# A change to a kernel

A Trainium2 kernel in Tile for eight cores. Each change is traced through the code before it is run; then its result is given, and at the end why.

## The inputs

From the reference program:

~~~python
kernel_name = 'mk_macaron_d1_jaxref_r4_f2dfef'
~~~

The reference program's inputs, by name, type and shape, before any split over the cores:

~~~text
L0_attn_x: bfloat16 [8, 512, 256]
L0_attn_Wq: bfloat16 [256, 1024]
L0_attn_Wk: bfloat16 [256, 1024]
L0_attn_Wv: bfloat16 [256, 1024]
L0_attn_W_pre_th: bfloat16 [16, 16]
L0_attn_W_post_th: bfloat16 [16, 16]
L0_attn_mem_k: bfloat16 [16, 4, 64]
L0_attn_mem_v: bfloat16 [16, 4, 64]
L0_attn_head_scale_params: bfloat16 [1, 16, 1, 1]
L0_attn_Wg: bfloat16 [256, 1024]
L0_attn_bg: bfloat16 [1024]
L0_attn_Wo: bfloat16 [1024, 256]
L0_ffn_cn_w1: bfloat16 [256, 256]
L0_ffn_cn_b1: bfloat16 [256]
L0_ffn_cn_w2: bfloat16 [256, 128]
L0_ffn_cn_b2: bfloat16 [128]
L0_ffn_cn_w3: bfloat16 [128, 64]
L0_ffn_cn_b3: bfloat16 [64]
L0_ffn_cn_w4: bfloat16 [64, 1]
L0_ffn_cn_b4: bfloat16 [1]
L0_ffn_gc_w1: bfloat16 [256, 128]
L0_ffn_gc_b1: bfloat16 [128]
L0_ffn_gc_w2: bfloat16 [128, 64]
L0_ffn_gc_b2: bfloat16 [64]
L0_ffn_gc_w3: bfloat16 [64, 1]
L0_ffn_gc_b3: bfloat16 [1]
L0_ffn_adaptive_range: bfloat16 [1]
~~~

## The kernel

This version passes the check below. Lines that stand in the diff are not repeated here, as marked.

~~~python
# ... lines 1 to 4 stand in the diff
BF = mybir.dt.bfloat16
ALU = mybir.AluOpType
AF = mybir.ActivationFunctionType
AX = mybir.AxisListType
H, DH, N, D, NM, KEEP = 16, 64, 512, 256, 4, 64
NG = N // 8
TILES = [(0, 15), (15, 31), (31, 47), (47, 64)]
NCH = [1, 2, 3, 4]
BATCH = [(0, 7), (7, 15), (15, 23), (23, 31), (31, 39), (39, 47), (47, 55), (55, 64)]
TB = [(0, 1), (2, 3), (4, 5), (6, 7)]
WB = [128, 128, 256, 256, 384, 384, 512, 528]
# ... lines 16 to 21 stand in the diff
    lo, hi = -8.0, 8.0
    for _ in range(80):
        m = 0.5 * (lo + hi)
        if 0.5 * math.erfc(-m / math.sqrt(2)) < p:
            lo = m
        else:
            hi = m
    return lo
def input_shard_spec():
# ... lines 31 to 76 stand in the diff
            tc.psum_pool(name="ps", bufs=2) as pp:
        def ps(tag, shape=(128, 512), dt=F32, bufs=None):
            return pp.tile(list(shape), dt, tag=tag, name="ps_" + tag, bufs=bufs or {"a": 2, "b": 2, "n": 2, "c": 1, "d": 1}[tag])
# ... lines 80 to 103 stand in the diff
        w3 = load([128, 64], Fi("cn_w3")[:, :], "w3")
        w4 = load([64, 1], Fi("cn_w4")[:, :], "w4")
        gw1 = load([128, 2, 128], Fi("gc_w1").rearrange("(k p) n -> p k n", p=128), "gw1")
        gw2 = load([128, 64], Fi("gc_w2")[:, :], "gw2")
# ... lines 108 to 121 stand in the diff
        V.tensor_scalar_mul(hb4[:], bia[:, 4:5], 0.5)
        hg3 = cp.tile([128, 1], F32, name="hg3")
        V.tensor_scalar_mul(hg3[:], gb3[:], 0.5)
        w4r = cp.tile([64, 128], BF, name="w4r")
        V.tensor_copy(w4r[:], w4[:].to_broadcast([64, 128]))
        gw3r = cp.tile([64, 128], BF, name="gw3r")
        V.tensor_copy(gw3r[:], gw3[:].to_broadcast([64, 128]))
        wall = at.tile([128, 4, 2, 1024], BF, name="wall", tag="mT")
        wq, wkk, wv, wg = [wall[:, i] for i in range(4)]
# ... lines 131 to 136 stand in the diff
        memv = load([4, 16, 64], A("mem_v").rearrange("h j d -> j h d"), "memv", G)
        bg = load([128, 8], A("bg").rearrange("(m p) -> p m", p=128), "bg", G)
# ... lines 139 to 164 stand in the diff
                wsq = cp.tile([16, 16], F32, name="wsq")
# ... lines 166 to 179 stand in the diff
            return b
        sigr = cp.tile([128, 1], F32, name="sigr")
# ... lines 182 to 188 stand in the diff
            for t in range(4):
                V.bn_stats(st[:, t, :], src[:, t, :])
# ... lines 191 to 198 stand in the diff
            for kc in range(2):
# ... lines 200 to 213 stand in the diff
            c1 = wk.tile([128, 1], BF, name="c1", bufs=1)
            S.activation(c1[:], p[:], AF.Gelu, bias=bf32[:, 6:7])
            p = ps("b", (64, 1))
            T.matmul(p[:], lhsT=gw2[:], rhs=c1[:], start=True, stop=True)
            c2 = wk.tile([64, 1], BF, name="c2", bufs=1)
            S.activation(c2[:], p[:], AF.Gelu, bias=bf32[0:64, 7:8])
            p = ps("b", (128, 1))
            T.matmul(p[:], lhsT=gw3r[:], rhs=c2[:], start=True, stop=True)
            thg = wk.tile([128, 1], F32, name="thg", bufs=1)
            S.activation(thg[:], p[:], AF.Tanh, bias=hg3[:], scale=0.5)
            al = wk.tile([128, 1], F32, name="al", bufs=1)
            V.tensor_scalar(out=al[:], in0=sgn, scalar1=bf32[:, 5:6], scalar2=0.3, op0=ALU.mult, op1=ALU.mult)
            be = wk.tile([128, 1], F32, name="be", bufs=1)
            V.tensor_scalar(out=be[:], in0=thg[:], scalar1=bf32[:, 5:6], scalar2=0.7, op0=ALU.mult, op1=ALU.mult)
            V.scalar_tensor_tensor(out=be[:], in0=be[:], scalar=0.1, in1=sgn, op0=ALU.add, op1=ALU.mult)
            HW = 256
            for cyc in range(3):
                for hh in range(2):
                    sl = slice(hh * HW, (hh + 1) * HW)
                    g1 = wk.tile([128, 2, HW], BF, name="g1")
                    for mo in range(2):
                        p = ps("a", (128, HW))
                        for k in range(2):
                            T.matmul(p[:], lhsT=w1[:, k, mo * 128:(mo + 1) * 128], rhs=st[:, k, sl], start=k == 0, stop=k == 1)
                        S.activation(g1[:, mo, :], p[:], AF.Gelu, bias=bf32[:, mo:mo + 1])
                    p = ps("b", (128, HW))
                    for k in range(2):
                        T.matmul(p[:], lhsT=w2[:, k, :], rhs=g1[:, k, :], start=k == 0, stop=k == 1)
                    g2 = wk.tile([128, HW], BF, name="g2")
                    S.activation(g2[:], p[:], AF.Gelu, bias=bf32[:, 2:3])
                    p = ps("c", (64, HW))
                    T.matmul(p[:], lhsT=w3[:], rhs=g2[:], start=True, stop=True)
                    g3 = wk.tile([64, HW], BF, name="g3")
                    S.activation(g3[:], p[:], AF.Gelu, bias=bf32[0:64, 3:4])
                    p = ps("d", (128, HW))
                    T.matmul(p[:], lhsT=w4r[:], rhs=g3[:], start=True, stop=True)
                    th = wk.tile([128, HW], BF, name="th")
                    S.activation(th[:], p[:], AF.Tanh, bias=hb4[:], scale=0.5)
                    cs = wk.tile([128, HW], BF, name="cs")
                    V.tensor_scalar(out=cs[:], in0=th[:], scalar1=al[:], scalar2=be[:], op0=ALU.mult, op1=ALU.add)
                    u = wk.tile([128, HW], BF, name="u")
                    w = wk.tile([128, HW], BF, name="w")
                    V.tensor_tensor(out=u[:], in0=cs[:], in1=st[:, 1, sl], op=ALU.mult)
                    V.tensor_tensor(out=w[:], in0=cs[:], in1=st[:, 0, sl], op=ALU.mult)
                    V.tensor_tensor(out=st[:, 0, sl], in0=st[:, 0, sl], in1=u[:], op=ALU.add)
                    V.tensor_tensor(out=st[:, 1, sl], in0=st[:, 1, sl], in1=w[:], op=ALU.subtract)
            for t in range(4):
                p = ps("a", (128, 256), BF)
                for k in range(2):
                    T.transpose(p[:, k * 128:(k + 1) * 128], st[:, k, t * 128:(t + 1) * 128], ident[:])
                V.scalar_tensor_tensor(out=dst[:, t, :], in0=p[:], scalar=0.5, in1=src[:, t, :], op0=ALU.mult, op1=ALU.add)
        x1 = cp.tile([128, 4, D], F32, name="x1")
# ... lines 266 to 272 stand in the diff
        V.tensor_tensor(out=msq[:], in0=memk[:], in1=memk[:], op=ALU.mult)
# ... lines 274 to 284 stand in the diff
        mp = ps("b", (128, 64))
        T.matmul(mp[:], lhsT=mkn[:].rearrange("k p d -> k (p d)"), rhs=ident[0:64, 0:64], start=True, stop=True)
# ... lines 287 to 329 stand in the diff
            for hf in range(2):
                p = ps("a")
                for k in range(2):
                    T.matmul(p[0:rows, :], lhsT=hT[:, k, 128 * c:128 * c + rows], rhs=wv[:, k, hf * 512:(hf + 1) * 512],
                             start=k == 0, stop=(k == 1 and c > 0))
# ... lines 335 to 362 stand in the diff
            e = et[b]
            for gi in range(g0, g1):
                L = 8 * gi + 12
                raw = wk.tile([128, 528], BF, name="raw", bufs=3)
                segs = [(0, min(L, 512))] + ([(512, L)] if L > 512 else [])
                for (a, c_) in segs:
                    p = ps("a")
                    for s_ in range(2):
                        for c in range(4):
                            T.matmul(p[32 * c:32 * c + 32, 0:c_ - a], lhsT=qblk[:, 2 * c + s_, gi, :], rhs=kT[:, 2 * c + s_, a:c_],
                                     start=s_ == 0, stop=s_ == 1, tile_position=(0, 32 * c))
                    S.mul(raw[:, a:c_], p[:, 0:c_ - a], rq[:, gi:gi + 1])
                for (a, c_) in segs:
                    p = ps("b")
# ... lines 377 to 383 stand in the diff
            lc = [LC(g) for g in range(g0, g1)]
            p = ps("n", (128, 9, 16))
            nc16 = max(lc) // 16
            for c in range(nc16):
                f = min(i for i in range(n) if lc[i] > 16 * c)
                T.matmul(p[:, f:n, :], lhsT=ident[:], rhs=src[:, f:n, 16 * c:16 * c + 16], start=c == 0, stop=c == nc16 - 1, skip_group_check=True)
            return p
        def select(b):
# ... lines 392 to 431 stand in the diff
            if g0 == 7:
                V.tensor_tensor(out=cur[:, 0:1, 0], in0=cur[:, 0:1, 0], in1=keepm, op=ALU.mult)
                V.copy_predicated(okall[:, 7:8], kinv[:], one1[:])
            for gi in range(g0, g1):
                w = LC(gi)
                V.tensor_scalar(out=mk[:, gi - g0, 0:w], in0=e[:, gi - g0, 0:w], scalar1=cur[:, gi - g0, 0:1], scalar2=None, op0=ALU.is_ge)
                G.tensor_tensor(out=e[:, gi - g0, 0:w], in0=mk[:, gi - g0, 0:w], in1=e[:, gi - g0, 0:w], op=ALU.mult)
        def post(b, t, mT, mT5):
            g0, g1 = BATCH[b]
            n = g1 - g0
            e = et[b]
            p = rowsum(e, b)
            z = wk.tile([128, 9], F32, name="z")
            V.reduce_sum(z[:, 0:n], p[:, 0:n, :], axis=AX.X)
            V.reciprocal(z[:, 0:n], z[:, 0:n])
            wz = wk.tile([128, 9, 128], BF, name="wz")
            for j in range(n):
                V.tensor_scalar_mul(wz[:, j, :], bpost[:].rearrange("k h i -> k (h i)"), z[:, j:j + 1])
            nch = NCH[t] + (1 if b == 7 else 0)
            off = g0 - TILES[t][0]
            for c in range(nch):
                rows = 128 if c < 4 else 4
                grp = list(range(n)) if c < 4 else [n - 1]
                for b0 in range(0, len(grp), 4):
                    sub = grp[b0:b0 + 4]
                    k = len(sub)
                    p = ps("c")
                    for j, li in enumerate(sub):
                        T.matmul(p[0:rows, j * 128:(j + 1) * 128], lhsT=e[:, li, 128 * c:128 * c + rows], rhs=wz[:, li, :], start=True, stop=True)
                    i_ = (off + sub[0]) * 8
                    dst = mT5[:].unsqueeze(1) if c == 4 else mT[:, c, :, i_:i_ + 8 * k].rearrange("j h (g i) -> j g h i", i=8)
                    S.copy(dst, p[0:rows, 0:128 * k].rearrange("j (g h i) -> j g h i", g=k, i=8))
        def av(t, mT, mT5):
            i0, i1 = 8 * TILES[t][0], 8 * TILES[t][1]
            ni = i1 - i0
            for m in range(8):
                p = ps("d", (128, 136))
                for p_ in range(2):
                    h = 2 * m + p_
                    for c in range(NCH[t]):
                        T.matmul(p[64 * p_:64 * p_ + 64, 0:ni], lhsT=vs[:, c, h * 64:(h + 1) * 64], rhs=mT[:, c, h, 0:ni],
                                 start=c == 0, stop=c == NCH[t] - 1 and t < 3, tile_position=(0, 64 * p_), skip_group_check=True)
                    if t == 3:
# ... lines 475 to 485 stand in the diff
                post(b, t, mT, mT5)
            av(t, mT, mT5)
        x2 = x1
        for t in range(4):
            p = ps("a", (128, 256))
            for m in range(8):
                T.matmul(p[:], lhsT=gate[:, m, t * 128:(t + 1) * 128], rhs=wo[:, m, :], start=m == 0, stop=m == 7)
            V.tensor_tensor(out=x2[:, t, :], in0=p[:], in1=x1[:, t, :], op=ALU.add)
        atc.__exit__(None, None, None)
        mine = cp.tile([128, 4 * D], BF, name="mine")
        ffn(x2, mine[:].rearrange("p (t d) -> p t d", t=4), "f2")
        lpc = tc.sbuf_pool(name="late", bufs=1)
        lp = lpc.__enter__()
        every = lp.tile([128, 8, 4 * D], BF, name="every")
        with tc.collective(replica_groups=[list(range(8))], shared_outs=[every[:]], sems=1) as cc:
            (recv,) = cc.sems
            cc.remote_dma_broadcast_einops(every[:], mine[:], remote_sem=recv, repeat="R p f -> S p R f")
            cc.wait_inc(recv, 16, acquire=[every[:]])
        for r in range(8):
            (SY if r % 2 else S).dma_start(out=out[r].rearrange("(t p) d -> p t d", p=128), in_=every[:, r, :].rearrange("p (t d) -> p t d", t=4))
        lpc.__exit__(None, None, None)
~~~

## The check

Each version is built for the chip and then run in the instruction-level simulator with its race detector on. The run must end, and the outputs must be finite and agree with the reference within bounds. A version can fail by a data race, a semaphore race, a deadlock, NaN or inf, wrong values, a read of memory that it has not written, or a refusal by the build. The simulator fills memory that was never written with NaN and refuses most reads of bytes that still belong to an earlier tile. Tile gives a tile its slot at its first write; tiles of one tag take their slots in the order in which the code first writes them, while other ready work may be reordered; a deadlock over slots is found when the kernel is built.

## Change 1, to the kernel above

~~~diff
--- before.py
+++ after.py
@@ -1,4 +1,5 @@
 import math
+import ml_dtypes
 import numpy as np
 from concourse import mybir
 F32 = mybir.dt.float32
@@ -16,6 +17,7 @@
 AIM = 59.5
 NPASS = 5
 U8 = mybir.dt.uint8
+U32 = mybir.dt.uint32
 def LC(gi):
     return (8 * gi + 12 + 15) // 16 * 16
 def _ndtri(p):
@@ -31,46 +33,45 @@
     return {"L0_attn_x": (("core_a", "core_b", "hbm"), None, None)}
 def _consts():
     p = np.arange(128)
-    ident = np.eye(128)
     d8 = (p[:, None] % 8 == np.arange(8)[None]).astype(float)
     tri = (np.arange(8)[None] <= p[:, None] % 8).astype(float)
     sel = np.zeros((128, 8, 16))
     for m in range(8):
         sel[:64, m, 2 * m] = 1
         sel[64:, m, 2 * m + 1] = 1
-    selT = np.zeros((128, 8, 128))
-    spread = np.zeros((128, 8, 128))
+    mats = np.concatenate([np.eye(128), d8, tri, sel.reshape(128, -1)], 1).astype(ml_dtypes.bfloat16)
+    selT = np.zeros((16, 8, 128))
+    spread = np.zeros((16, 8, 128))
     for m in range(8):
         selT[2 * m, m, :64] = 1
         selT[2 * m + 1, m, 64:] = 1
     for g in range(16):
         for i in range(8):
             spread[g, i, g * 8 + i] = 1
+    rows16 = np.concatenate([selT.reshape(16, -1), spread.reshape(16, -1)], 1).astype(np.float32)
     sgn = np.where(p < 64, 1.0, -1.0)[:, None]
     zt = np.zeros((128, NG))
     sl = np.ones((128, NG))
-    kidx = np.zeros((128, NG, 8))
+    lch = np.zeros((128, NG))
     for gi in range(NG):
-        kidx[:, gi, :] = (LC(gi) - 64 + np.arange(1, 9))[None]
+        lch[:, gi] = LC(gi) / 2
         for i8 in range(8):
             n = 8 * gi + i8 + 5
             z = _ndtri(1 - AIM / n) if n > 64 else -1.5
             zt[i8::8, gi] = z
             sl[i8::8, gi] = n * math.exp(-z * z / 2) / math.sqrt(2 * math.pi)
     keep = (56 + p[:, None] % 8 + 5 > 64).astype(float)
-    parts = [ident, d8, tri, sel.reshape(128, -1), selT.reshape(128, -1), spread.reshape(128, -1), sgn, zt, sl, keep,
-             kidx.reshape(128, -1)]
-    offs, o = [], 0
-    for a in parts:
-        offs.append((o, a.shape[1]))
-        o += a.shape[1]
-    return np.ascontiguousarray(np.concatenate(parts, 1).astype(np.float32)), offs
+    k8 = np.broadcast_to(63.0 - np.arange(8)[None], (128, 8))
+    parts = [sgn, zt, sl, keep, k8, lch]
+    return mats, rows16, np.ascontiguousarray(np.concatenate(parts, 1).astype(np.float32))
 def kernel(tc, ins, outs):
     nc = tc.nc
     out = outs[0]
     V, S, G, T, SY = nc.vector, nc.scalar, nc.gpsimd, nc.tensor, nc.sync
-    carr, coffs = _consts()
-    cdram = nc.inline_tensor(carr, name="kconsts")
+    mats, rows16, vecs = _consts()
+    mats_d = nc.inline_tensor(mats, name="kmats")
+    rows_d = nc.inline_tensor(rows16, name="krows")
+    vecs_d = nc.inline_tensor(vecs, name="kvecs")
     A = lambda n: ins["L0_attn_" + n]
     Fi = lambda n: ins["L0_ffn_" + n]
     with tc.sbuf_pool(name="const", bufs=1) as cp, tc.sbuf_pool(name="work", bufs=2) as wk, \
@@ -80,24 +81,21 @@
         atc = tc.sbuf_pool(name="att", bufs=1)
         at = atc.__enter__()
         xb = cp.tile([128, 4, D], BF, name="xb")
-        S.preload_act_table_set("natural_log_exp_and_others")
         SY.dma_start(out=xb[:], in_=A("x")[0].rearrange("(t p) d -> p t d", p=128))
-        ct = cp.tile([128, carr.shape[1]], F32, name="ct")
-        SY.dma_start(out=ct[:], in_=cdram[:, :])
-        cv = [ct[:, o:o + n] for o, n in coffs]
-        ident_f, d8, tri = cv[0], cv[1], cv[2]
-        selT = cv[4].rearrange("p (m q) -> p m q", m=8)
-        spread = cv[5].rearrange("p (m q) -> p m q", m=8)
-        sgn = cv[6]
-        ident = cp.tile([128, 128], BF, name="ident")
-        V.tensor_copy(ident[:], ident_f)
-        selb = cp.tile([128, 8, 16], BF, name="selb")
-        V.tensor_copy(selb[:], cv[3].rearrange("p (m q) -> p m q", m=8))
-        trib = cp.tile([128, 8], BF, name="trib")
-        V.tensor_copy(trib[:], tri)
+        cm = cp.tile([128, mats.shape[1]], BF, name="cm")
+        S.dma_start(out=cm[:], in_=mats_d[:, :])
+        cvt = cp.tile([128, vecs.shape[1]], F32, name="cvt")
+        SY.dma_start(out=cvt[:], in_=vecs_d[:, :])
+        ident, d8, trib = cm[:, 0:128], cm[:, 128:136], cm[:, 136:144]
+        selb = cm[:, 144:272].rearrange("p (m q) -> p m q", m=8)
+        sgn, zt, sl_, keepm, k8, lch = cvt[:, 0:1], cvt[:, 1:65], cvt[:, 65:129], cvt[:, 129:130], cvt[:, 130:138], cvt[:, 138:202]
+        onesm = cp.tile([128, 1], BF, name="onesm")
+        V.memset(onesm[:], 1.0 / N)
+        mhalf = cp.tile([128, 4], F32, name="mhalf")
+        V.memset(mhalf[:], -0.5)
         def load(shape, src, name, eng=None, dt=BF):
             t = (at if name in ("wq", "wkk", "wv", "wg", "wo") else cp).tile(list(shape), dt, name=name)
-            (eng or S).dma_start(out=t[:], in_=src)
+            (eng or SY).dma_start(out=t[:], in_=src)
             return t
         w1 = load([128, 2, 256], Fi("cn_w1").rearrange("(k p) n -> p k n", p=128), "w1")
         w2 = load([128, 2, 128], Fi("cn_w2").rearrange("(k p) n -> p k n", p=128), "w2")
@@ -108,14 +106,14 @@
         gw3 = load([64, 1], Fi("gc_w3")[:, :], "gw3")
         bia = cp.tile([128, 8], BF, name="bia")
         V.memset(bia[:], 0.0)
-        G.dma_start(out=bia[:, 0:2], in_=Fi("cn_b1").rearrange("(k p) -> p k", p=128))
-        G.dma_start(out=bia[:, 2:3], in_=Fi("cn_b2").rearrange("(p k) -> p k", k=1))
-        G.dma_start(out=bia[0:64, 3:4], in_=Fi("cn_b3").rearrange("(p k) -> p k", k=1))
-        G.dma_start(out=bia[:, 4:5], in_=Fi("cn_b4").rearrange("(p k) -> p k", p=1).to_broadcast([128, 1]))
-        G.dma_start(out=bia[:, 5:6], in_=Fi("adaptive_range").rearrange("(p k) -> p k", p=1).to_broadcast([128, 1]))
-        G.dma_start(out=bia[:, 6:7], in_=Fi("gc_b1").rearrange("(p k) -> p k", k=1))
-        G.dma_start(out=bia[0:64, 7:8], in_=Fi("gc_b2").rearrange("(p k) -> p k", k=1))
-        gb3 = load([128, 1], Fi("gc_b3").rearrange("(p k) -> p k", p=1).to_broadcast([128, 1]), "gb3", G)
+        S.dma_start(out=bia[:, 0:2], in_=Fi("cn_b1").rearrange("(k p) -> p k", p=128))
+        S.dma_start(out=bia[:, 2:3], in_=Fi("cn_b2").rearrange("(p k) -> p k", k=1))
+        S.dma_start(out=bia[0:64, 3:4], in_=Fi("cn_b3").rearrange("(p k) -> p k", k=1))
+        S.dma_start(out=bia[:, 4:5], in_=Fi("cn_b4").rearrange("(p k) -> p k", p=1).to_broadcast([128, 1]))
+        S.dma_start(out=bia[:, 5:6], in_=Fi("adaptive_range").rearrange("(p k) -> p k", p=1).to_broadcast([128, 1]))
+        S.dma_start(out=bia[:, 6:7], in_=Fi("gc_b1").rearrange("(p k) -> p k", k=1))
+        S.dma_start(out=bia[0:64, 7:8], in_=Fi("gc_b2").rearrange("(p k) -> p k", k=1))
+        gb3 = load([128, 1], Fi("gc_b3").rearrange("(p k) -> p k", p=1).to_broadcast([128, 1]), "gb3", S)
         bf32 = cp.tile([128, 8], F32, name="bf32")
         V.tensor_copy(bf32[:], bia[:])
         hb4 = cp.tile([128, 1], F32, name="hb4")
@@ -131,6 +129,11 @@
         for i, n in enumerate(("Wq", "Wk", "Wv", "Wg")):
             SY.dma_start(out=wall[:, i], in_=A(n).rearrange("(k p) n -> p k n", p=128))
         wo = load([128, 8, 256], A("Wo").rearrange("(m p) n -> p m n", p=128), "wo", SY)
+        cr = at.tile([16, 2, 8, 128], F32, name="cr")
+        SY.dma_start(out=cr[:].rearrange("p a m q -> p (a m q)"), in_=rows_d[:, :])
+        selT = at.tile([16, 8, 128], BF, name="selT")
+        G.tensor_copy(selT[:], cr[:, 0])
+        spread = cr[:, 1]
         wpre = load([16, 16], A("W_pre_th")[:, :], "wpre", G)
         wpost = load([16, 16], A("W_post_th")[:, :], "wpost", G)
         memk = load([64, 64], A("mem_k").rearrange("h j d -> (h j) d"), "memk", G)
@@ -139,26 +142,26 @@
         hsc = load([128, 8], A("head_scale_params").rearrange("a (m p) b c -> (a b c) p m", p=2)[0:1, 0, :].to_broadcast([128, 8]), "hsc", G)
         G.dma_start(out=hsc[64:128, :], in_=A("head_scale_params").rearrange("a (m p) b c -> (a b c) p m", p=2)[0:1, 1, :].to_broadcast([64, 8]))
         nbg = cp.tile([128, 8], F32, name="nbg")
-        V.tensor_scalar_mul(nbg[:], bg[:], -1.0)
+        V.tensor_scalar_mul(nbg[:], bg[:], 0.5)
         hscf = cp.tile([128, 8], F32, name="hscf")
-        V.tensor_copy(hscf[:], hsc[:])
+        V.tensor_scalar_mul(hscf[:], hsc[:], 0.5)
         qblk = at.tile([128, 8, NG, 32], BF, name="qblk")
         G.memset(qblk[:], 0.0)
         et = []
         for b, (g0, g1) in enumerate(BATCH):
             e = at.tile([128, g1 - g0, WB[b]], BF, name="et%d" % b)
-            G.memset(e[:], 0.0)
+            lo_ = 8 * g0 + 12
+            G.memset(e[:, :, lo_:WB[b]], 0.0)
             et.append(e)
-        kidx = cv[10].rearrange("p (g k) -> p g k", k=8)
         kinv = cp.tile([128, 1], U8, name="kinv")
-        V.tensor_scalar(out=kinv[:], in0=cv[9], scalar1=0.5, scalar2=None, op0=ALU.is_lt)
+        V.tensor_scalar(out=kinv[:], in0=keepm, scalar1=0.5, scalar2=None, op0=ALU.is_lt)
         one1 = cp.tile([128, 1], F32, name="one1")
         V.memset(one1[:], 1.0)
         def blk(w, name):
-            wx = cp.tile([16, 16, 8], F32, name=name + "x")
+            wx = cp.tile([16, 16, 8], BF, name=name + "x")
             V.tensor_copy(wx[:], w[:].unsqueeze(2).to_broadcast([16, 16, 8]))
             p = ps("a", (128, 16))
-            T.matmul(p[:], lhsT=wx[:].rearrange("k g i -> k (g i)"), rhs=ident_f[0:16, 0:16], start=True, stop=True)
+            T.matmul(p[:], lhsT=wx[:].rearrange("k g i -> k (g i)"), rhs=ident[0:16, 0:16], start=True, stop=True)
             s = cp.tile([128, 16], F32, name=name + "s")
             V.tensor_copy(s[:], p[:])
             if name == "bpre":
@@ -166,14 +169,12 @@
                 V.tensor_tensor(out=wsq[:], in0=w[:], in1=w[:], op=ALU.mult)
                 ssr = cp.tile([16, 1], F32, name="ssr")
                 V.reduce_sum(ssr[:], wsq[:], axis=AX.X)
-                idx8 = cp.tile([16, 16, 8], F32, name="idx8")
-                V.tensor_copy(idx8[:], ident_f[0:16, 0:16].unsqueeze(2).to_broadcast([16, 16, 8]))
                 p2 = ps("b", (128, 1))
-                T.matmul(p2[:], lhsT=idx8[:].rearrange("k g i -> k (g i)"), rhs=ssr[:], start=True, stop=True)
+                for i in range(8):
+                    T.matmul(p2[:], lhsT=spread[:, i, :], rhs=ssr[:], start=i == 0, stop=i == 7)
                 V.tensor_scalar(out=sigr[:], in0=p2[:], scalar1=1.5625, scalar2=1e-12, op0=ALU.mult, op1=ALU.add)
-                S.activation(sigr[:], sigr[:], AF.Ln)
-                S.activation(rsig[:], sigr[:], AF.Exp, scale=-0.5)
-                S.activation(sigr[:], sigr[:], AF.Exp, scale=0.5)
+                G.tensor_tensor(out=rsig[:], in0=sigr[:], in1=mhalf[:, 0:1], op=ALU.pow)
+                V.tensor_tensor(out=sigr[:], in0=sigr[:], in1=rsig[:], op=ALU.mult)
             b = cp.tile([128, 16, 8], BF, name=name)
             V.tensor_tensor(out=b[:], in0=s[:].unsqueeze(2).to_broadcast([128, 16, 8]),
                             in1=d8.unsqueeze(1).to_broadcast([128, 16, 8]), op=ALU.mult)
@@ -182,7 +183,7 @@
         rsig = cp.tile([128, 1], F32, name="rsig")
         bpre = blk(wpre, "bpre")
         bpost = blk(wpost, "bpost")
-        def layernorm(src, hT, off):
+        def layernorm(src, hT, off, use_pow=False, mean=None):
             h = wk.tile([128, 4, D], BF, name="ln_h", bufs=1)
             st = wk.tile([128, 4, 6], F32, name="ln_st", bufs=1)
             mv = wk.tile([128, 4, 2], F32, name="ln_mv", bufs=1)
@@ -191,8 +192,11 @@
                 V.bn_aggr(mv[:, t, :], st[:, t, :])
             r = wk.tile([128, 4], F32, name="ln_r", bufs=1)
             V.tensor_scalar_add(r[:], mv[:, :, 1], 1e-5)
-            S.activation(r[:], r[:], AF.Ln)
-            S.activation(r[:], r[:], AF.Exp, scale=-0.5)
+            if use_pow:
+                G.tensor_tensor(out=r[:], in0=r[:], in1=mhalf[:], op=ALU.pow)
+            else:
+                S.activation(r[:], r[:], AF.Ln)
+                S.activation(r[:], r[:], AF.Exp, scale=-0.5)
             for t in range(4):
                 V.tensor_scalar(out=h[:, t, :], in0=src[:, t, :], scalar1=mv[:, t, 0:1], scalar2=r[:, t:t + 1],
                                 op0=ALU.subtract, op1=ALU.mult)
@@ -200,14 +204,18 @@
                 p = ps("a", (128, 512), BF)
                 for t in range(4):
                     T.transpose(p[:, t * 128:(t + 1) * 128], h[:, t, kc * 128:(kc + 1) * 128], ident[:])
-                V.tensor_copy(hT[:, kc, off:off + 512], p[:])
+                (S.copy if kc else V.tensor_copy)(hT[:, kc, off:off + 512], p[:])
+            if mean is not None:
+                for kc in range(2):
+                    p = ps("b", (128, 1))
+                    for t in range(4):
+                        T.matmul(p[:], lhsT=h[:, t, kc * 128:(kc + 1) * 128], rhs=onesm[:], start=t == 0, stop=t == 3)
+                    V.tensor_copy(mean[:, kc:kc + 1], p[:])
         def ffn(src, dst, pre):
             st = cp.tile([128, 2, 512], BF, name=pre + "st")
-            layernorm(src, st, 0)
-            hm = wk.tile([128, 2], F32, name="hm", bufs=1)
-            V.reduce_sum(hm[:], st[:], axis=AX.X)
             hmb = wk.tile([128, 2], BF, name="hmb", bufs=1)
-            V.tensor_scalar_mul(hmb[:], hm[:], 1.0 / N)
+            S.preload_act_table_set("natural_log_exp_and_others")
+            layernorm(src, st, 0, mean=hmb)
             p = ps("b", (128, 1))
             for k in range(2):
                 T.matmul(p[:], lhsT=gw1[:, k, :], rhs=hmb[:, k:k + 1], start=k == 0, stop=k == 1)
@@ -266,7 +274,17 @@
         ffn(xb, x1, "f1")
         hT = at.tile([128, 2, 516], BF, name="hT")
         V.memset(hT[:, :, 0:4], 0.0)
-        layernorm(x1, hT, 4)
+        layernorm(x1, hT, 4, use_pow=True)
+        def proj(w, m):
+            p = ps("a")
+            for k in range(2):
+                T.matmul(p[:], lhsT=w[:, k, m * 128:(m + 1) * 128], rhs=hT[:, k, 4:516], start=k == 0, stop=k == 1)
+            return p
+        gate = at.tile([128, 8, 512], BF, name="gate")
+        for m in range(8):
+            p = proj(wg, m)
+            S.activation(gate[:, m, :], p[:], AF.Tanh, scale=0.5, bias=nbg[:, m:m + 1])
+            V.tensor_scalar(out=gate[:, m, :], in0=gate[:, m, :], scalar1=1.0, scalar2=hscf[:, m:m + 1], op0=ALU.add, op1=ALU.mult)
         kT = at.tile([128, 8, 516], BF, name="kT")
         mss = cp.tile([64, 1], F32, name="mss")
         msq = cp.tile([64, 64], F32, name="msq")
@@ -274,11 +292,8 @@
         V.reduce_sum(mss[:], msq[:], axis=AX.X)
         lnb = cp.tile([128, 1], F32, name="lnb")
         V.memset(lnb[:], 20.0 * math.log(2.0))
-        def rsq(dst, src, p0):
-            V.tensor_scalar_max(dst, src, 1e-24)
-            S.activation(dst, dst, AF.Ln, scale=2.0 ** 40)
-            S.activation(dst, dst, AF.Exp, scale=-0.5, bias=lnb[0:p0, :])
-        rsq(mss[:], mss[:], 64)
+        V.tensor_scalar_max(mss[:], mss[:], 1e-24)
+        G.tensor_tensor(out=mss[:], in0=mss[:], in1=mhalf[0:64, 0:1], op=ALU.pow)
         mkn = cp.tile([64, 2, 64], BF, name="mkn")
         for p_ in range(2):
             V.tensor_scalar_mul(mkn[:, p_, :], memk[:], mss[:])
@@ -287,43 +302,55 @@
         mpv = mp[:].rearrange("q (m p j) -> q m p j", p=2, j=4)
         V.tensor_copy(kT[0:64, :, 0:4], mpv[0:64, :, 0, :])
         V.tensor_copy(kT[64:128, :, 0:4], mpv[64:128, :, 1, :])
-        def proj(w, m):
-            p = ps("a")
-            for k in range(2):
-                T.matmul(p[:], lhsT=w[:, k, m * 128:(m + 1) * 128], rhs=hT[:, k, 4:516], start=k == 0, stop=k == 1)
-            return p
-        ssq = ps("d", (16, 512))
-        for m in range(8):
-            p = proj(wq, m)
-            sq = wk.tile([128, 512], BF, name="sq")
-            S.activation(sq[:], p[:], AF.Square)
-            s_ = m % 2
-            for p_ in range(2):
-                c0 = (2 * s_ + p_) * 8
-                V.tensor_copy(qblk[p_ * 64:(p_ + 1) * 64, m, :, c0:c0 + 8],
-                              p[p_ * 64:(p_ + 1) * 64, :].rearrange("q (g i) -> q g i", i=8))
-            T.matmul(ssq[:], lhsT=selb[:, m, :], rhs=sq[:], start=m == 0, stop=m == 7)
-        rq16 = at.tile([16, 512], F32, name="rq16")
-        rsq(rq16[:], ssq[:], 16)
-        rp = ps("c", (128, NG))
-        for i in range(8):
-            T.matmul(rp[:], lhsT=spread[0:16, i, :], rhs=rq16[:].rearrange("k (g i) -> k g i", i=8)[:, :, i], start=i == 0, stop=i == 7)
-        rq = at.tile([128, NG], F32, name="rq")
-        V.tensor_scalar_mul(rq[:], rp[:], 10.0)
+        def rsq(dst, src, p0):
+            V.tensor_scalar_max(dst, src, 1e-24)
+            S.activation(dst, dst, AF.Ln, scale=2.0 ** 40)
+            S.activation(dst, dst, AF.Exp, scale=-0.5, bias=lnb[0:p0, :])
         ksb = kT[:, :, 4:516]
         ssk = ps("d", (16, 512))
         for m in range(8):
             p = proj(wkk, m)
             S.copy(ksb[:, m, :], p[:])
-            sq = wk.tile([128, 512], BF, name="sq")
-            S.activation(sq[:], p[:], AF.Square)
+            sq = wk.tile([128, 512], BF, name="sq", bufs=3)
+            if m % 2:
+                G.tensor_tensor(out=sq[:], in0=ksb[:, m, :], in1=ksb[:, m, :], op=ALU.mult)
+            else:
+                V.tensor_tensor(out=sq[:], in0=ksb[:, m, :], in1=ksb[:, m, :], op=ALU.mult)
             T.matmul(ssk[:], lhsT=selb[:, m, :], rhs=sq[:], start=m == 0, stop=m == 7)
+        ssq = ps("c", (16, 512))
+        for m in range(8):
+            p = proj(wq, m)
+            qs = wk.tile([128, 512], BF, name="qs", bufs=3)
+            S.copy(qs[:], p[:])
+            sq = wk.tile([128, 512], BF, name="sq", bufs=3)
+            if m % 2:
+                G.tensor_tensor(out=sq[:], in0=qs[:], in1=qs[:], op=ALU.mult)
+            else:
+                V.tensor_tensor(out=sq[:], in0=qs[:], in1=qs[:], op=ALU.mult)
+            s_ = m % 2
+            for p_ in range(2):
+                c0 = (2 * s_ + p_) * 8
+                V.tensor_copy(qblk[p_ * 64:(p_ + 1) * 64, m, :, c0:c0 + 8],
+                              qs[p_ * 64:(p_ + 1) * 64, :].rearrange("q (g i) -> q g i", i=8))
+            T.matmul(ssq[:], lhsT=selb[:, m, :], rhs=sq[:], start=m == 0, stop=m == 7)
+        S.preload_act_table_set("natural_log_exp_and_others")
         rk16 = at.tile([16, 512], F32, name="rk16")
         rsq(rk16[:], ssk[:], 16)
+        rkh = at.tile([16, 2, 512], BF, name="rkh")
+        V.tensor_copy(rkh[:, 0], rk16[:])
+        V.tensor_tensor(out=rkh[:, 1], in0=rk16[:], in1=rkh[:, 0], op=ALU.subtract)
         for m in range(8):
             p = ps("b")
-            T.matmul(p[:], lhsT=selT[0:16, m, :], rhs=rk16[:], start=True, stop=True)
+            for k in range(2):
+                T.matmul(p[:], lhsT=selT[:, m, :], rhs=rkh[:, k], start=k == 0, stop=k == 1)
             V.tensor_tensor(out=kT[:, m, 4:516], in0=ksb[:, m, :], in1=p[:], op=ALU.mult)
+        rq16 = at.tile([16, 512], F32, name="rq16")
+        rsq(rq16[:], ssq[:], 16)
+        rp = ps("b", (128, NG))
+        for i in range(8):
+            T.matmul(rp[:], lhsT=spread[:, i, :], rhs=rq16[:].rearrange("k (g i) -> k g i", i=8)[:, :, i], start=i == 0, stop=i == 7)
+        rq = at.tile([128, NG], F32, name="rq")
+        V.tensor_scalar_mul(rq[:], rp[:], 10.0)
         vs = at.tile([128, 5, 1024], BF, name="vs")
         for c in range(5):
             rows = 128 if c < 4 else 4
@@ -335,28 +362,22 @@
                 if c == 0:
                     T.matmul(p[:], lhsT=ident[0:4, :], rhs=memv[:].rearrange("j h d -> j (h d)")[:, hf * 512:(hf + 1) * 512],
                              start=False, stop=True)
-                S.copy(vs[0:rows, c, hf * 512:(hf + 1) * 512], p[0:rows, :])
-        gate = at.tile([128, 8, 512], BF, name="gate")
-        for m in range(8):
-            p = proj(wg, m)
-            ge = wk.tile([128, 512], F32, name="ge")
-            S.activation(ge[:], p[:], AF.Exp, scale=-1.0, bias=nbg[:, m:m + 1])
-            V.tensor_scalar_add(ge[:], ge[:], 1.0)
-            V.reciprocal(ge[:], ge[:])
-            V.tensor_scalar_mul(gate[:, m, :], ge[:], hscf[:, m:m + 1])
-        ident_r = ident
+                V.tensor_copy(vs[0:rows, c, hf * 512:(hf + 1) * 512], p[0:rows, :])
         cur_all = at.tile([128, NG, 2], F32, name="cur_all")
-        lo_all = at.tile([128, NG, 2], F32, name="lo_all")
-        hi_all = at.tile([128, NG, 2], F32, name="hi_all")
+        lh_all = at.tile([128, NG, 2, 2], F32, name="lh_all")
+        lo_all, hi_all = lh_all[:, :, 0, :], lh_all[:, :, 1, :]
+        nt_all = at.tile([128, NG], F32, name="nt_all")
+        s1_all = at.tile([128, NG], F32, name="s1_all")
         okall = at.tile([128, NG], F32, name="okall")
         V.memset(okall[:], 1.0)
-        zt, st_, keepm = cv[7], cv[8], cv[9]
-        V.tensor_scalar_mul(cur_all[:, :, 0], zt, sigr[:])
-        S.activation(cur_all[:, :, 0], cur_all[:, :, 0], AF.Exp)
+        V.tensor_scalar_mul(nt_all[:], zt, sigr[:])
+        S.activation(nt_all[:], nt_all[:], AF.Exp)
+        V.tensor_scalar(out=cur_all[:, :, 0].bitcast(U32), in0=nt_all[:].bitcast(U32), scalar1=1, scalar2=None, op0=ALU.bitwise_or)
+        V.tensor_scalar_mul(nt_all[:], cur_all[:, :, 0], -1.0)
         V.tensor_scalar_mul(lo_all[:, :, 0], cur_all[:, :, 0], 0.0)
-        V.tensor_scalar(out=lo_all[:, :, 1], in0=st_, scalar1=rsig[:], scalar2=AIM, op0=ALU.mult, op1=ALU.add)
+        V.tensor_scalar(out=lo_all[:, :, 1], in0=sl_, scalar1=rsig[:], scalar2=AIM, op0=ALU.mult, op1=ALU.add)
         V.tensor_scalar_mul(hi_all[:, :, 0], cur_all[:, :, 0], 201.0)
-        V.tensor_scalar(out=hi_all[:, :, 1], in0=st_, scalar1=rsig[:], scalar2=-200.0, op0=ALU.mult, op1=ALU.mult)
+        V.tensor_scalar(out=hi_all[:, :, 1], in0=sl_, scalar1=rsig[:], scalar2=-200.0, op0=ALU.mult, op1=ALU.mult)
         V.tensor_scalar_add(hi_all[:, :, 1], hi_all[:, :, 1], AIM)
         def produce(b):
             g0, g1 = BATCH[b]
@@ -377,7 +398,6 @@
                     T.matmul(p[:, 0:c_ - a], lhsT=bpre[:].rearrange("k h i -> k (h i)"), rhs=raw[:, a:c_], start=True, stop=True)
                     S.activation(e[:, gi - g0, a:c_], p[:, 0:c_ - a], AF.Exp)
                 G.tensor_tensor(out=e[:, gi - g0, L - 8:L], in0=e[:, gi - g0, L - 8:L], in1=trib[:], op=ALU.mult)
-        mkbufs = [at.tile([128, 9, 528], BF, name="mkb%d" % i) for i in range(0)]
         def rowsum(src, b):
             g0, g1 = BATCH[b]
             n = g1 - g0
@@ -392,40 +412,43 @@
             g0, g1 = BATCH[b]
             n = g1 - g0
             e = et[b]
-            cur, lo, hi = cur_all[:, g0:g1, :], lo_all[:, g0:g1, :], hi_all[:, g0:g1, :]
+            cur, lh = cur_all[:, g0:g1, :], lh_all[:, g0:g1, :, :]
+            lo, hi = lh[:, :, 0, :], lh[:, :, 1, :]
+            mk = at.tile([128, 9, 528], BF, name="mk", tag="mk%d" % (b % 3), bufs=1)
             for ps_ in range(NPASS):
-                last = ps_ == NPASS - 1
-                mk = at.tile([128, 9, 528], BF, name="mk", tag="mk", bufs=2)
-                for gi in range(g0, g1):
-                    w = LC(gi)
-                    V.tensor_scalar(out=mk[:, gi - g0, 0:w], in0=e[:, gi - g0, 0:w], scalar1=cur[:, gi - g0, 0:1], scalar2=None,
-                                    op0=ALU.is_lt if last else ALU.is_ge)
-                p = rowsum(mk, b)
-                V.reduce_sum(cur[:, :, 1], p[:, 0:n, :], axis=AX.X)
-                if not last:
-                    up = wk.tile([128, 9, 2], U8, name="up")
-                    V.tensor_scalar(out=up[:, 0:n, 0], in0=cur[:, :, 1], scalar1=63.5, scalar2=None, op0=ALU.is_ge)
-                    V.tensor_scalar(out=up[:, 0:n, 1], in0=cur[:, :, 1], scalar1=63.5, scalar2=None, op0=ALU.is_lt)
-                    V.copy_predicated(lo, up[:, 0:n, 0:1].to_broadcast([128, n, 2]), cur)
-                    V.copy_predicated(hi, up[:, 0:n, 1:2].to_broadcast([128, n, 2]), cur)
-                    dd = wk.tile([128, 9, 2], F32, name="dd")
+                if ps_ == 0:
+                    for gi in range(g0, g1):
+                        w = LC(gi)
+                        S.activation(mk[:, gi - g0, 0:w], e[:, gi - g0, 0:w], AF.Sign, bias=nt_all[:, gi:gi + 1],
+                                     accum_out=s1_all[:, gi:gi + 1])
+                    V.scalar_tensor_tensor(out=cur[:, :, 1], in0=s1_all[:, g0:g1], scalar=0.5, in1=lch[:, g0:g1], op0=ALU.mult, op1=ALU.add)
+                else:
+                    for gi in range(g0, g1):
+                        w = LC(gi)
+                        V.tensor_scalar(out=mk[:, gi - g0, 0:w], in0=e[:, gi - g0, 0:w], scalar1=cur[:, gi - g0, 0:1], scalar2=None, op0=ALU.is_ge)
+                    p = rowsum(mk, b)
+                    V.reduce_sum(cur[:, :, 1], p[:, 0:n, :], axis=AX.X)
+                up = wk.tile([128, 9, 2], U8, name="up", bufs=3)
+                V.tensor_scalar(out=up[:, 0:n, 0], in0=cur[:, :, 1], scalar1=63.5, scalar2=None, op0=ALU.is_ge)
+                V.tensor_scalar(out=up[:, 0:n, 1], in0=cur[:, :, 1], scalar1=63.5, scalar2=None, op0=ALU.is_lt)
+                V.copy_predicated(lh, up[:, 0:n, :].unsqueeze(3).to_broadcast([128, n, 2, 2]), cur.unsqueeze(2).to_broadcast([128, n, 2, 2]))
+                if ps_ < NPASS - 1:
+                    dd = wk.tile([128, 9, 2], F32, name="dd", bufs=3)
                     V.tensor_tensor(out=dd[:, 0:n, :], in0=lo, in1=hi, op=ALU.subtract)
                     V.reciprocal(dd[:, 0:n, 1], dd[:, 0:n, 1])
-                    f = wk.tile([128, 9], F32, name="fr")
+                    f = wk.tile([128, 9], F32, name="fr", bufs=3)
                     V.scalar_tensor_tensor(out=f[:, 0:n], in0=lo[:, :, 1], scalar=-AIM, in1=dd[:, 0:n, 1], op0=ALU.add, op1=ALU.mult)
                     V.scalar_tensor_tensor(out=f[:, 0:n], in0=f[:, 0:n], scalar=1.0, in1=dd[:, 0:n, 0], op0=ALU.min, op1=ALU.mult)
                     V.tensor_tensor(out=cur[:, :, 0], in0=lo[:, :, 0], in1=f[:, 0:n], op=ALU.subtract)
-                    if ps_ == NPASS - 2:
-                        V.tensor_scalar(out=up[:, 0:n, 0], in0=hi[:, :, 1], scalar1=55.5, scalar2=None, op0=ALU.is_ge)
-                        V.copy_predicated(cur[:, :, 0], up[:, 0:n, 0], hi[:, :, 0])
             for gi in range(g0, g1):
                 w = LC(gi)
+                V.tensor_scalar(out=mk[:, gi - g0, 0:w], in0=e[:, gi - g0, 0:w], scalar1=hi[:, gi - g0, 0:1], scalar2=None, op0=ALU.is_lt)
                 G.tensor_tensor(out=mk[:, gi - g0, 0:w], in0=mk[:, gi - g0, 0:w], in1=e[:, gi - g0, 0:w], op=ALU.mult)
             y8 = wk.tile([128, 9, 8], F32, name="y8")
             for gi in range(g0, g1):
                 V.max(y8[:, gi - g0, :], mk[:, gi - g0, 0:LC(gi)])
             oh = wk.tile([128, 9, 8], F32, name="oh")
-            V.tensor_tensor(out=oh[:, 0:n, :], in0=kidx[:, g0:g1, :], in1=cur[:, :, 1:2].to_broadcast([128, n, 8]), op=ALU.is_equal)
+            V.tensor_tensor(out=oh[:, 0:n, :], in0=k8.unsqueeze(1).to_broadcast([128, n, 8]), in1=hi[:, :, 1:2].to_broadcast([128, n, 8]), op=ALU.is_equal)
             V.reduce_sum(okall[:, g0:g1], oh[:, 0:n, :], axis=AX.X)
             V.tensor_tensor(out=oh[:, 0:n, :], in0=oh[:, 0:n, :], in1=y8[:, 0:n, :], op=ALU.mult)
             V.reduce_sum(cur[:, :, 0], oh[:, 0:n, :], axis=AX.X)
@@ -475,11 +498,10 @@
                         T.matmul(p[64 * p_:64 * p_ + 64, ni - 8:ni], lhsT=vs[0:4, 4, h * 64:(h + 1) * 64], rhs=mT5[:, h, :],
                                  start=False, stop=True, tile_position=(0, 64 * p_), skip_group_check=True)
                 V.tensor_tensor(out=gate[:, m, i0:i1], in0=p[:, 0:ni], in1=gate[:, m, i0:i1], op=ALU.mult)
-        for t, bl in enumerate(TB):
+        for t in range(3, -1, -1):
             mT = at.tile([128, 4, H, 136], BF, name="mT", tag="mT")
             mT5 = wk.tile([4, H, 8], BF, name="mT5", bufs=1)
-            tg0, tg1 = TILES[t]
-            for b in bl:
+            for b in TB[t][::-1]:
                 produce(b)
                 if b > 0:
                     select(b)
~~~

### Trace

1. Hunks in order.
   - Constants become `mats` [128,272] BF, `rows16` [16,2048] F32 and `vecs` [128,202] F32, loaded into `cm`, `cvt` and `cr`; new `onesm`, `mhalf`, `selT`.
   - Bias loads move to `S`.
   - `nbg` and `hscf` are scaled by 0.5.
   - The `et` memsets shrink to `lo_:WB[b]`.
   - `blk` uses bf16 and eight `spread` matmuls.
   - `layernorm` gains a pow path and a mean through PSUM tag "b".
   - The gate moves ahead and uses Tanh.
   - K runs before Q, with `sq`/`qs` at 3 bufs; `ssk` is on "d", `ssq` on "c", `rp` on "b".
   - `rkh` splits the K norm.
   - `lh_all`, `nt_all`, `s1_all` are new; `mk` has tags mk0 to mk2.
   - `select` keeps the threshold in `hi`; the tile and batch loops run backwards.

2. Constant columns. `mats` is 128+8+8+128 = 272, and `selb = cm[:, 144:272]` ends there. `vecs` is 1+64+64+1+8+64 = 202, and `lch` is 138:202. `rows16` is 1024+1024, matching `cr` of 2·8·128. All slices land on their data.

3. Are bytes of `et` left unwritten by the shorter memset? For gi = g0, L = 8·g0+12 = `lo_`, so `produce` writes 0:lo_. Later gi write 0:L with larger L, and the memset supplies the rest. Batch 0: 12:128 zeroed. Batch 7: g0 = 55, 452:528 zeroed, and gi = 63 writes 0:516. Every byte up to `WB[b]` has a writer.

4. `blk`: `wx` and `ident[0:16, 0:16]` are both BF; `spread[:, i, :]` and `ssr` are both F32 on 16 partitions. The eight `spread[:, i, :]` matmuls have disjoint columns g·8+i, so their sum in `p2` places `ssr[g]` on partition 8g+i. `sigr` times `sigr`^-0.5 is the square root. Whether GpSimd accepts pow the Trainium skill does not say; all three operands lie in SBUF, as that engine requires.

5. Mean: `lhsT=h[:, t, ...]` against 1/512 over four t, start at t = 0 and stop at t = 3, gives the token mean per feature. `hmb` is written before `gw1` reads it. Gate: tanh(0.5x+0.5b)+1 times hsc/2 equals sigmoid times hsc.

6. PSUM. The tags hold a 2, b 2, n 2, c 1, d 1, eight banks. `ssk` on "d" is open while `proj` rotates "a"; `ssq` on "c" likewise. `rsq` reads `ssk` and `ssq`; "c" and "d" are next used in `post` and `av`, after those reads in code order. No tag waits on a reader coming later in its own order. `wall` shares tag mT, and its last reader, the `wv` matmuls, precedes the first `mT` write.

7. First pass of `select`: `bitwise_or` makes the threshold's float bits odd, so a bf16 `e` cannot equal it. The Sign sum over LC columns is 2·count − LC; 0.5·s1 + LC/2 gives the count. Columns L:LC are zero and contribute −1. The values agree with the `is_ge` count.

8. The merged `copy_predicated`: `up` slot 0 guards `lh[..., 0, :]`, slot 1 guards `lh[..., 1, :]`; shapes are [128,n,2,2] on each side. Final: with c elements at or above `hi`, the 64th largest is index 63−c below it, and `k8[j]` = 63−j matches j = 63−c. Five evaluations all feed the bracket. That line closes the ranking.

9. `mk` slots: b = 7 takes mk1, 6 takes mk0, 5 takes mk2, 4 takes mk1 again after batch 7's readers. In `rowsum`, f restricts reads to tiles with lc > 16c, all written. Reversed tiles write disjoint `gate` columns.

10. Space: one extra `mk` buffer plus `cr` is large growth, so the pools are added up in bytes per partition, small tiles rounded to 32. A tile with fewer partitions still takes its bytes on all of them.
   - Pool att: mT/wall 17408, wo 4096, cr 8192, selT 2048, qblk 32768, et 1792+2048+8192+12288+8192+9504 = 42016, hT 2080, gate 8192, kT 8256, rk16, rkh and rq16 6144, rq 256, vs 10240, cur/lh/nt/s1/ok 2304, mk 3·9504 = 28512. Sum 172512.
   - Pool work: ln and small tiles 2400, g1 2048, g2, g3, th, cs, u, w 6144, raw 3168, sq 3072, qs 3072, up/dd/fr 576, y8/oh 1152, z 128, wz 4608, mT5 256. Sum 26624.
   - Pool const: xb 2048, cm 544, cvt 832, onesm and mhalf 64, FFN weights 2368, bias tiles 160, w4r and gw3r 512, wpre, wpost and memk 192, memv 2048, bg, hsc, nbg, hscf 128, kinv and one1 64, blk tiles 1312 with sigr and rsig, the two st 4096, x1 4096, mss, msq, lnb, mkn 576, mine 2048. Sum 21088.
   - Total 220224.

11. The limit: the Trainium skill's page SBUF — State Buffer gives 224 KiB active and about 208 KiB usable once the 16 KiB descriptor scratch is taken, that is 212992. The total exceeds it by 7232.

12. Does the same count admit the version before? There `ct` is 2962·4 = 11848 in place of `cm` and `cvt`, `mk` is 19008, `ge` 4096, with no `cr`, `selT`, `rkh`, `qs`. att comes to 150208, work to 26464, const to 33064: 209736, which is 3256 under 212992. The count agrees with that version building, and the change adds 10488.

13. Can a lifetime shorten the sum? `atc.__exit__` stands after the last `T.matmul` on `wo`, so att, work and const are open together through attention. Here only tiles of one tag share slots, and `cr`, `qblk`, `et`, `mk` have different tags. `lp` opens after the exit. `G.dma_start` still runs for `wpre` and others, so the scratch remains in use. If the full 224 KiB (229376) were granted, the total would fit; that is the one open point.

14. Weighing: no data race, uninitialised read or wrong value follows from the selection, the shortened memset or the reversed order. The forecast fault is space: three open pools want 220224 bytes against about 208 KiB, met at the build, before any run.

Verdict before the run: the build refuses it (chance of passing: 42 in 100).

### Result

The version was refused by the build.

~~~text
ValueError: Not enough space for pool "att" with 168.46875 kb per partition, max_allocated=0 in MemoryType.SB. There was 161.25 kb per partition left
Pool allocated at kernel.py:99
~~~

## Trying a fix

Steps 10 and 11 found it: 168.46875 kb is step 10's 172512 bytes for att, and 161.25 kb is 165120. The shortfall is 7392, against 7232 in step 11. Sharing a slot between `cr` (8192) and `mk0` suffices, since their uses never overlap.

~~~diff
--- before.py
+++ after.py
@@ -130,5 +130,5 @@
             SY.dma_start(out=wall[:, i], in_=A(n).rearrange("(k p) n -> p k n", p=128))
         wo = load([128, 8, 256], A("Wo").rearrange("(m p) n -> p m n", p=128), "wo", SY)
-        cr = at.tile([16, 2, 8, 128], F32, name="cr")
+        cr = at.tile([16, 2, 8, 128], F32, name="cr", tag="mk0", bufs=1)
         SY.dma_start(out=cr[:].rearrange("p a m q -> p (a m q)"), in_=rows_d[:, :])
         selT = at.tile([16, 8, 128], BF, name="selT")
~~~

`cr` needs 8192 bytes and fits the 9504 of `mk0`, so att falls to 164320, 800 under the limit. The last reads of `cr` are the `rp` matmuls; `mk0` is first written in `select(6)`, later in code order, so no slot cycle arises. The build stopped before any run, so a fault in the new instructions, such as pow on GpSimd or the `U32` bitwise_or, may still be hidden. Chance of passing: 77 in 100.

The patched version passed the check.

The run confirms that a shared slot ends the shortage; the patched version was not run on a chip. The patch cures the fault and gives up no part of the change. It adds a slot wait on `mk0` that the data already impose: the Sign pass there reads `e`, which already depends on `rq` and so on the `rp` matmuls. The small margin could be widened, since `rk16`, `rkh` and `rq16` are also dead before `select`.

## Why change 1 failed

The builder sums one `bufs` set of slots per tag in a pool, and the sum must fit what the pools already open leave; the code and the message show this rule. Before the change two `mk` buffers sufficed, and the F32 constants lay in `const` as `ct`. Dropping `ct` freed less than the third `mk` tag, `cr`, `selT`, `rkh`, `nt_all` and `s1_all` added to `att`.

On a chip. The build refuses this version, so no program exists and nothing reaches a chip.

The trace in hindsight. Steps 10 and 11 decided it.

Step 12 is false in "const to 33064": `ct` takes 11872 bytes once padded to 32, so const is 33088, the total 209760 instead of "209736", the margin about 3,100 instead of "3256", and the growth 10464 instead of "10488".

Step 11's "exceeds it by 7232" is 160 bytes below the true shortfall; the printed tiles do not explain the difference.

The result settles step 13's open point: the full 224 KiB is not granted. Step 4 left pow on GpSimd open; the patched version keeps it and passes build and simulator.

To carry over. When a change adds staging tiles and an extra buffer to a pool that stays open with others, add up every tag's `bufs` times the padded bytes per partition of its largest tile, counting a 16-partition tile in full, and compare with what the other open pools leave.
